# A change to a kernel

A Trainium2 kernel in Tile for eight cores. Each change is traced through the code before it is run; then its result is given, and at the end why.

## The reference

~~~python
import numpy as np
import jax
import jax.numpy as jnp
def _softmax(x, axis=-1):
    return jax.nn.softmax(x, axis=axis)
def _gelu(x):
    return jax.nn.gelu(x, approximate=True)
def _silu(x):
    return jax.nn.silu(x)
def _sigmoid(x):
    return jax.nn.sigmoid(x)
def _layernorm(x, axis=-1, eps=1e-05):
    m = jnp.mean(x, axis=axis, keepdims=True)
    v = jnp.var(x, axis=axis, keepdims=True)
    return (x - m) / jnp.sqrt(v + eps)
def _scatter_add(tgt, idx, src, axis=0):
    return tgt.at[idx].add(src)
def _segment_sum(src, seg, n):
    return jax.ops.segment_sum(src, seg, n)
kernel_name = 'mk_xattn_ffn_d1_seqx_r4_bd3beb'
def setup_float32(seed: int=0):
    np.random.seed(seed)
    _w = jnp.asarray
    def _rec_inputs():
        import jax
        import jax.numpy as jnp
        _rk = jax.random.key(0)
        x = 7.22e-05 + 1 * jax.random.normal(jax.random.fold_in(_rk, 1), (2, 512, 256), jnp.float32)
        _lenS = 512 - jax.random.randint(jax.random.fold_in(_rk, 7), (2,), 0, max(1, 512 // 4) + 1, jnp.int32)
        _lenS2 = 1024 - jax.random.randint(jax.random.fold_in(_rk, 8), (2,), 0, max(1, 1024 // 4) + 1, jnp.int32)
        _ctx_1024P = jax.random.normal(jax.random.fold_in(_rk, 11), (2, 16, 256), jnp.float32)
        _ctx_1024c = jax.random.dirichlet(jax.random.fold_in(_rk, 511), 0.3 * jnp.ones((16,), jnp.float32), (2, 1024))
        _ctx_1024t = jnp.einsum('bsk,bkd->bsd', _ctx_1024c, _ctx_1024P)
        _ctx_1024t = _ctx_1024t * jax.lax.rsqrt(jnp.mean(jnp.square(_ctx_1024t)) + 1e-12) * 0.953939
        ctx_1024 = 4.13588e-05 + 0.999923 * (_ctx_1024t + 0.3 * jax.random.normal(jax.random.fold_in(_rk, 611), (2, 1024, 256), jnp.float32))
        return (x, ctx_1024)
    x, ctx_1024 = _rec_inputs()
    def _L0_xattn_setup():
        import jax, jax.numpy as jnp
        import numpy as np
        B, S, E, H = (4, 512, 256, 16)
        D = E // H
        key = jax.random.key(0)
        ks = jax.random.split(key, 12)
        s_in = 1.0 / np.sqrt(E)
        inp = {'query': jax.random.normal(ks[0], (B, S, E), jnp.float32), 'key': jax.random.normal(ks[1], (B, S, E), jnp.float32), 'value': jax.random.normal(ks[2], (B, S, E), jnp.float32), 'Wq': jax.random.normal(ks[3], (H, E, D), jnp.float32) * s_in, 'bq': jax.random.normal(ks[4], (H, D), jnp.float32) * s_in, 'Wk': jax.random.normal(ks[5], (H, E, D), jnp.float32) * s_in, 'bk': jax.random.normal(ks[6], (H, D), jnp.float32) * s_in, 'Wv': jax.random.normal(ks[7], (H, E, D), jnp.float32) * s_in, 'bv': jax.random.normal(ks[8], (H, D), jnp.float32) * s_in, 'Wo': jax.random.normal(ks[9], (E, E), jnp.float32) * s_in, 'bo': jax.random.normal(ks[10], (E,), jnp.float32) * s_in}
        return inp
    _L0_xattn_all = _L0_xattn_setup()
    _L0_xattn_in = {k: v for k, v in _L0_xattn_all.items() if k in ('Wq', 'bq', 'Wk', 'bk', 'Wv', 'bv', 'Wo', 'bo')}
    del _L0_xattn_all
    def _L0_ffn_setup():
        import math
        import jax, jax.numpy as jnp
        import numpy as np
        TOP_K = 2
        _GELU_C = math.sqrt(2.0 / math.pi)
        def gelu_new(x):
            return 0.5 * x * (1.0 + jnp.tanh(_GELU_C * (x + 0.044715 * x * x * x)))
        key = jax.random.key(0)
        ks = jax.random.split(key, 6)
        B, T, C, E, H = (2, 512, 256, 8, 1024)
        s_in = 1.0 / math.sqrt(C)
        s_hid = 1.0 / math.sqrt(H)
        return {'x': jax.random.normal(ks[0], (B, T, C), dtype=jnp.float32), 'router_w': jax.random.normal(ks[1], (E, C), dtype=jnp.float32) * s_in, 'w_fc': jax.random.normal(ks[2], (E, C, H), dtype=jnp.float32) * s_in, 'b_fc': jax.random.normal(ks[3], (E, H), dtype=jnp.float32) * 0.02, 'w_proj': jax.random.normal(ks[4], (E, H, C), dtype=jnp.float32) * s_hid, 'b_proj': jax.random.normal(ks[5], (E, C), dtype=jnp.float32) * 0.02}
    _L0_ffn_all = _L0_ffn_setup()
    _L0_ffn_in = {k: v for k, v in _L0_ffn_all.items() if k in ('router_w', 'w_fc', 'b_fc', 'w_proj', 'b_proj')}
    del _L0_ffn_all
    return {'x': x, 'ctx_1024': ctx_1024, 'L0_xattn_Wq': _L0_xattn_in['Wq'], 'L0_xattn_bq': _L0_xattn_in['bq'], 'L0_xattn_Wk': _L0_xattn_in['Wk'], 'L0_xattn_bk': _L0_xattn_in['bk'], 'L0_xattn_Wv': _L0_xattn_in['Wv'], 'L0_xattn_bv': _L0_xattn_in['bv'], 'L0_xattn_Wo': _L0_xattn_in['Wo'], 'L0_xattn_bo': _L0_xattn_in['bo'], 'L0_ffn_router_w': _L0_ffn_in['router_w'], 'L0_ffn_w_fc': _L0_ffn_in['w_fc'], 'L0_ffn_b_fc': _L0_ffn_in['b_fc'], 'L0_ffn_w_proj': _L0_ffn_in['w_proj'], 'L0_ffn_b_proj': _L0_ffn_in['b_proj']}
def reference_float32(x, ctx_1024, L0_xattn_Wq, L0_xattn_bq, L0_xattn_Wk, L0_xattn_bk, L0_xattn_Wv, L0_xattn_bv, L0_xattn_Wo, L0_xattn_bo, L0_ffn_router_w, L0_ffn_w_fc, L0_ffn_b_fc, L0_ffn_w_proj, L0_ffn_b_proj):
    import jax
    import jax.numpy as jnp
    def _L0_xattn_ref(query, key, value, Wq, bq, Wk, bk, Wv, bv, Wo, bo):
        import jax, jax.numpy as jnp
        import numpy as np
        B, S, E, H = (4, 512, 256, 16)
        D = E // H
        q = jnp.einsum('bse,hed->bhsd', query, Wq) + bq[None, :, None, :]
        k = jnp.einsum('bse,hed->bhsd', key, Wk) + bk[None, :, None, :]
        v = jnp.einsum('bse,hed->bhsd', value, Wv) + bv[None, :, None, :]
        scale = 1.0 / jnp.sqrt(jnp.asarray(D, q.dtype))
        scores = jnp.einsum('bhsd,bhtd->bhst', q, k) * scale
        weights = jax.nn.softmax(scores, axis=-1)
        attn = jnp.einsum('bhst,bhtd->bhsd', weights, v)
        x = attn.transpose(0, 2, 1, 3).reshape(query.shape[0], query.shape[1], -1)
        return x @ Wo + bo
    def _L0_ffn_ref(x, router_w, w_fc, b_fc, w_proj, b_proj):
        import math
        import jax, jax.numpy as jnp
        import numpy as np
        TOP_K = 2
        _GELU_C = math.sqrt(2.0 / math.pi)
        def gelu_new(x):
            return 0.5 * x * (1.0 + jnp.tanh(_GELU_C * (x + 0.044715 * x * x * x)))
        B, T, C = x.shape
        E = router_w.shape[0]
        N = B * T
        xf = x.reshape(N, C)
        logits = xf @ router_w.T
        probs = jax.nn.softmax(logits, axis=-1)
        topk_probs, topk_idx = jax.lax.top_k(probs, TOP_K)
        topk_probs = topk_probs / jnp.sum(topk_probs, axis=-1, keepdims=True)
        combine = jnp.zeros((N, E), dtype=x.dtype).at[jnp.arange(N)[:, None], topk_idx].add(topk_probs)
        h = gelu_new(jnp.einsum('nc,ech->neh', xf, w_fc) + b_fc)
        out = jnp.einsum('neh,ehc->nec', h, w_proj) + b_proj
        y = jnp.einsum('nec,ne->nc', out, combine)
        return y.reshape(B, T, C)
    x = x + _L0_xattn_ref(_layernorm(x, axis=-1), ctx_1024, ctx_1024, L0_xattn_Wq, L0_xattn_bq, L0_xattn_Wk, L0_xattn_bk, L0_xattn_Wv, L0_xattn_bv, L0_xattn_Wo, L0_xattn_bo)
    x = x + _L0_ffn_ref(_layernorm(x, axis=-1), L0_ffn_router_w, L0_ffn_w_fc, L0_ffn_b_fc, L0_ffn_w_proj, L0_ffn_b_proj)
    return x
_drawn_inputs = setup_float32
def setup_float32(seed=0):
    import zlib
    import numpy as np
    out = dict(_drawn_inputs(seed))
    spreads = {}
    factors = {'L0_xattn_bk': 8.0, 'L0_ffn_b_fc': 6.806, 'L0_ffn_b_proj': 4.464}
    for name, (base, spread) in spreads.items():
        noise = np.random.default_rng([zlib.crc32(name.encode()), seed]).standard_normal(out[name].shape)
        drawn = base * np.exp(spread * noise) if base else spread * noise
        out[name] = jnp.asarray(drawn.astype(out[name].dtype))
    for name, factor in factors.items():
        out[name] = (out[name] * factor).astype(out[name].dtype)
    return out
def setup_inputs():
    return {k: jnp.asarray(v).astype(jnp.bfloat16) for k, v in setup_float32(0).items()}
def reference(**inputs):
    out = reference_float32(**{k: v.astype(jnp.float32) for k, v in inputs.items()})
    return jax.tree.map(lambda v: v.astype(jnp.bfloat16), out)
~~~

## The kernel

This version passes the check below.

~~~python
import numpy as np
from concourse import mybir
import concourse.bass as bass
BF = mybir.dt.bfloat16
F32 = mybir.dt.float32
ALU = mybir.AluOpType
AF = mybir.ActivationFunctionType
AX = mybir.AxisListType
P = 128
HT = 64
ORDER = (
    "idb ln1 masks tc0 xn_ wkc0 w0 wqc0 tb ce00 ce01 tx w1 bc w2 xt k00 q0 tc1 ke00a qbd00 w3 ke00b "
    "w4 wkc1 qbd01 qx0 w5 S0 ce10 ce11 k10 wqc1 X0 k01 ke10 S1 w6 w7 ke01 w8 X1 v3a v3b S2 ve3 S3 X2 "
    "q1 k11 qbd10 sa_p qbd11 qx1 X3 S4 ke11 v0a v0b sa_v X4 S5 ve0 sb_p v1a X5 sb_v v1b S6 ve1 v2a "
    "X6 S7 sr_p v2b sr_v AV0 ve2 X7 AV1 S8 AV2 X8 S9 AV3 AV4 X9 AV5 S10 AV6 X10 AV7 S11 hm8 km00 "
    "km01 km10 km11 c1vA X11 S12 c2pA AV8 c2vA X12 S13 c3pA X13 S14 c3vA AV9 AV10 X14 AV11 S15 AV12 "
    "X15 AV13 bnd_w bnd_p bnd_v c4vA AV14 c5vA c4pA c4wA AV15 fcA0 c1vB fcA4 biA0 c2pB fcA1 biA4 "
    "fcA2 c2vB fcA6 biA1 c3pB biA2 geA0 fcA7 c3vB fcA3 pjA0 biA3 biA6 geA1 c5pA fcA5 c4vB c5wA biA7 "
    "c4pB pjA1 c4wB biA5 geA3 c6pA c5vB fcB0 geA2 c6vA fcB2 biB0 c5pB c6aA fcB1 c6wA c5wB fcB3 cbA0 "
    "biB1 pjA3 cbA1 geB0 biB2 c6pB pjA2 c6vB biB3 c6aB c7pA fcB4 c6wB geB1 c7vA fcB6 cbA2 biB4 c7pB "
    "fcB5 cbA3 fcB7 biB5 pjB0 biB6 geB2 biB7 pjB1 c7vB cbB0 geB3 c8pA pjB2 cbB1 c8vA finA c8pB pjB3 "
    "cbB2 c8vB cbB3 finB ldr"
).split()
SCORE_LIMIT = 80.0
def input_shard_spec():
    return {
        "x": ("core_a", ("core_b", "hbm"), None),
        "ctx_1024": ("core_a", None, None),
    }
def kernel(tc, ins, outs):
    nc = tc.nc
    out = outs[0]
    x_in = ins["x"][0]
    ctx_in = ins["ctx_1024"][0]
    cp = tc.alloc_tile_pool(name="const", bufs=1)
    wp = tc.alloc_tile_pool(name="wts", bufs=1)
    wk = tc.alloc_tile_pool(name="work", bufs=1)
    ep = tc.alloc_tile_pool(name="exps", bufs=8)
    psS = tc.alloc_tile_pool(name="psS", bufs=2, space=bass.MemoryType.PSUM)
    psM = tc.alloc_tile_pool(name="psM", bufs=2, space=bass.MemoryType.PSUM)
    psC = tc.alloc_tile_pool(name="psC", bufs=1, space=bass.MemoryType.PSUM)
    psA = tc.alloc_tile_pool(name="psA", bufs=1, space=bass.MemoryType.PSUM)
    x_sb = wk.tile([P, 256], BF, name="x_sb")
    x_h = wk.tile([HT, 2, 256], BF, name="x_h")
    ctx_sb = wk.tile([P, 8, 256], BF, name="ctx_sb")
    wqr = wp.tile([P, 2, 8, 2, 16], BF, name="wqr")
    wkr = wp.tile([P, 2, 8, 2, 16], BF, name="wkr")
    wq = wp.tile([P, 2, 2, 8, 16], BF, name="wq")
    wkk = wp.tile([P, 2, 2, 8, 16], BF, name="wkk")
    wv = wp.tile([P, 16, 2, 16], BF, name="wv")
    wo = wp.tile([P, 2, 256], BF, name="wo")
    br1 = wp.tile([4, P], BF, name="br1")
    br2 = wp.tile([66, P], BF, name="br2")
    bo = wp.tile([1, 256], BF, name="bo")
    rw = wp.tile([8, 256], BF, name="rw")
    bp = wp.tile([8, 256], BF, name="bp")
    wfc = [wp.tile([P, 2, 1024], BF, name=f"wfc{e}") for e in range(8)]
    wpr = [wp.tile([P, 8, 256], BF, name=f"wpr{e}") for e in range(8)]
    ones1 = cp.tile([1, P], BF, name="ones1")
    mhalf = cp.tile([P, 1], F32, name="mhalf")
    identf = cp.tile([P, P], F32, name="identf")
    identb = cp.tile([P, P], BF, name="identb")
    zz = cp.tile([P, 512], BF, name="zz")
    hmask = cp.tile([P, 4], F32, name="hmask")
    hmask8 = cp.tile([P, 8], F32, name="hmask8")
    junk = cp.tile([P, 1], BF, name="junk")
    v_sb = wk.tile([P, 8, 16, 17], BF, name="v_sb")
    with tc.manual_schedule():
        ctx_v = ctx_in.rearrange("(p t) c -> p t c", p=P)
        wq_v = ins["L0_xattn_Wq"].rearrange("h (p j) d -> p h (j d)", j=2)
        wk_v = ins["L0_xattn_Wk"].rearrange("h (p j) d -> p h (j d)", j=2)
        wo_v = ins["L0_xattn_Wo"].rearrange("(r q d) c -> q r d c", q=2, d=16)
        nc.sync.dma_start(out=x_sb[:], in_=x_in)
        nc.scalar.dma_start(out=ctx_sb[:, 0:4, :], in_=ctx_v[:, 0:4, :])
        nc.sync.dma_start(out=wkr[:, 0], in_=wk_v[:, 0:8])
        nc.scalar.dma_start(out=wqr[:, 0], in_=wq_v[:, 0:8])
        nc.sync.dma_start(out=br1[2:4, :], in_=ins["L0_xattn_bk"].rearrange("(g h) d -> g (h d)", g=2))
        nc.sync.dma_start(out=br1[0:2, :], in_=ins["L0_xattn_bq"].rearrange("(g h) d -> g (h d)", g=2))
        nc.sync.dma_start(out=ctx_sb[:, 4:8, :], in_=ctx_v[:, 4:8, :])
        nc.sync.dma_start(out=wv[:], in_=ins["L0_xattn_Wv"].rearrange("h (p j) d -> p h (j d)", j=2))
        nc.sync.dma_start(out=wkr[:, 1], in_=wk_v[:, 8:16])
        nc.sync.dma_start(out=wqr[:, 1], in_=wq_v[:, 8:16])
        def load_fc(e):
            nc.sync.dma_start(out=wfc[e][:], in_=ins["L0_ffn_w_fc"][e].rearrange("(p j) h -> p j h", j=2))
        load_fc(0)
        nc.sync.dma_start(out=br2[0:64, :], in_=ins["L0_ffn_b_fc"].rearrange("e (k p) -> (e k) p", p=P))
        nc.sync.dma_start(out=br2[64:66, :].rearrange("q (r d) -> q r d", d=16),
                          in_=ins["L0_xattn_bv"].rearrange("(r q) d -> q r d", q=2))
        load_fc(1)
        for q in range(2):
            nc.sync.dma_start(out=wo[:, q, :], in_=wo_v[q])
        nc.sync.dma_start(out=x_h[:], in_=x_in.rearrange("(f p) c -> p f c", f=2))
        nc.sync.dma_start(out=bo[:], in_=ins["L0_xattn_bo"].rearrange("(o c) -> o c", o=1))
        load_fc(2)
        nc.sync.dma_start(out=rw[:], in_=ins["L0_ffn_router_w"][:, :])
        nc.sync.dma_start(out=bp[:], in_=ins["L0_ffn_b_proj"][:, :])
        for e in range(3, 8):
            load_fc(e)
        for e in range(8):
            nc.sync.dma_start(out=wpr[e][:], in_=ins["L0_ffn_w_proj"][e].rearrange("(k p) c -> p k c", p=P))
        nc.gpsimd.memset(identf[:], 0.0)
        nc.gpsimd.affine_select(out=identf[:], in_=identf[:], compare_op=ALU.not_equal, fill=1.0, base=0,
                                pattern=[[-1, P]], channel_multiplier=1)
        nc.vector.memset(zz[:], 0.0)
        nc.scalar.activation(junk[:], zz[:, 0:1], AF.Exp)
        nc.gpsimd.memset(mhalf[:], -0.5)
        nc.vector.memset(ones1[:], 1.0)
        def stats(src, n, name):
            st = wk.tile([n, 6], F32, name=f"st_{name}")
            mv = wk.tile([n, 2], F32, name=f"mv_{name}")
            rs = wk.tile([n, 1], F32, name=f"rs_{name}")
            ve = wk.tile([n, 1], F32, name=f"ve_{name}")
            nc.vector.bn_stats(st[:], src)
            nc.vector.bn_aggr(mv[:], st[:])
            nc.vector.tensor_scalar(ve[:], mv[:, 1:2], 1e-5, None, ALU.add)
            nc.gpsimd.tensor_tensor(rs[:], ve[:], mhalf[0:n, :], ALU.pow)
            return mv, rs
        steps = {}
        def step(f, name=None):
            steps[name or f.__name__] = f
            return f
        nc.gpsimd.memset(v_sb[:, :, :, 16:17], 1.0)
        st1 = {}
        @step
        def idb():
            nc.vector.tensor_copy(identb[:], identf[:])
        @step
        def ln1():
            st1["mv"], st1["rs"] = stats(x_sb[:], P, "a")
        @step
        def masks():
            nc.vector.tensor_reduce(hmask[:], identf[:].rearrange("p (r h d) -> p h r d", r=2, d=16), axis=AX.XY, op=ALU.add)
        def relay(dst, src, g):
            def f():
                nc.gpsimd.tensor_copy(dst[:, g].rearrange("p j h d -> p h j d"), src[:, g])
            return f
        for g in range(2):
            step(relay(wkk, wkr, g), f"wkc{g}")
            step(relay(wq, wqr, g), f"wqc{g}")
        ctxT = wk.tile([P, 2, 8, P], BF, name="ctxT")
        kT = wk.tile([P, 2, 8, P], BF, name="kT")
        qbd = wk.tile([P, 2, 2, 4, HT], BF, name="qbd")
        xn = wk.tile([P, 256], BF, name="xn")
        xnT = wk.tile([P, 2, P], BF, name="xnT")
        bcol1 = wp.tile([P, 4], F32, name="bcol1")
        tpcs = {}
        def ctx_transpose(hf):
            tpc = psS.tile([P, 2, 4, P], BF, name=f"tpc{hf}", tag="s")
            tpcs[hf] = tpc
            for j in range(2):
                for t in range(4):
                    nc.tensor.transpose(tpc[:, j, t, :], ctx_sb[:, hf * 4 + t, j::2], identb[:])
        def ctx_ev(hf, j):
            dst = ctxT[:, j, hf * 4:hf * 4 + 4, :]
            if j == 0:
                nc.scalar.copy(dst, tpcs[hf][:, j])
            else:
                nc.vector.tensor_copy(dst, tpcs[hf][:, j])
        kps, vps = {}, {}
        def k_mm(g, hf):
            kp = psM.tile([P, 4, P], F32, name=f"kp{g}{hf}", tag="m")
            for j in range(2):
                nc.tensor.matmul(kp[:], lhsT=wkk[:, g, j], rhs=ctxT[:, j, hf * 4:hf * 4 + 4, :],
                                 start=(j == 0), stop=(j == 1))
            kps[g, hf] = kp
        def k_ev(g, hf, lo, hi, on_act):
            dst = kT[:, g, hf * 4 + lo:hf * 4 + hi, :]
            src = kps[g, hf][:, lo:hi, :]
            if on_act:
                nc.scalar.activation(dst, src, AF.Identity, bias=bcol1[:, 2 + g:3 + g])
            else:
                nc.vector.tensor_scalar(dst, src, bcol1[:, 2 + g:3 + g], None, ALU.add)
        def v_proj(t2, t):
            if t == 0:
                vps[t2] = psM.tile([P, 2, 256], F32, name=f"vp{t2}", tag="m")
            for j in range(2):
                nc.tensor.matmul(vps[t2][:, t, :], lhsT=ctxT[:, j, t2 * 2 + t, :], rhs=wv[:, :, j, :],
                                 start=(j == 0), stop=(j == 1))
        def v_ev(t2):
            nc.vector.tensor_copy(v_sb[:, t2 * 2:t2 * 2 + 2, :, 0:16],
                                  vps[t2][:].rearrange("p t (h d) -> p t h d", h=16))
        qps = {}
        def q_mm(g):
            qp = psM.tile([P, P], F32, name=f"qp{g}", tag="m")
            for j in range(2):
                nc.tensor.matmul(qp[:], lhsT=wq[:, g, j], rhs=xnT[:, j, :], start=(j == 0), stop=(j == 1))
            qps[g] = qp
        def q_bd(g, hf):
            nc.vector.scalar_tensor_tensor(qbd[:, g, hf],
                                           qps[g][:, hf * HT:hf * HT + HT].unsqueeze(1).to_broadcast([P, 4, HT]),
                                           bcol1[:, g:g + 1], hmask[:].unsqueeze(2).to_broadcast([P, 4, HT]),
                                           ALU.add, ALU.mult)
        units = [(hf, g, tq) for hf in range(2) for g in range(2) for tq in range(4)]
        sps, ess = {}, {}
        avs = {}
        def S(u):
            hf, g, tq = units[u]
            sp = psS.tile([P, 2, 2, 4, HT], F32, name=f"sp{u}", tag="s")
            sps[u] = sp
            for t in range(2):
                for r in range(2):
                    sl = slice(64 * r, 64 * r + 64)
                    nc.tensor.matmul(sp[:, r, t], lhsT=kT[sl, g, tq * 2 + t, :], rhs=qbd[sl, g, hf],
                                     start=True, stop=True)
        def X(u):
            es = ep.tile([P, 2, 2, 4, HT], BF, name=f"es{u}", tag="es")
            ess[u] = es
            nc.scalar.activation(es[:], sps[u][:], AF.Exp, scale=0.25)
        def AV(u):
            hf, g, tq = units[u]
            first = u % 8 == 0
            if first:
                avs[hf] = psA.tile([P, 8, 34], F32, name=f"av{hf}", tag="av")
            av = avs[hf]
            for k in range(8):
                t, i = k // 4, k % 4
                pr = g * 4 + i
                nc.tensor.matmul(av[:, pr, :], lhsT=ess[u][:, i // 2, t, (i % 2) * 2:(i % 2) * 2 + 2, :],
                                 rhs=v_sb[:, tq * 2 + t, 2 * pr:2 * pr + 2, :],
                                 start=(first and k == 0), stop=(u % 8 == 7 and k == 7), skip_group_check=True)
        wtile = psA.tile([P, 512], F32, name="warm", tag="av")
        def warm(n):
            for _ in range(n):
                nc.tensor.matmul(wtile[:], lhsT=zz[:, 0:P], rhs=zz[:], start=True, stop=True)
        warm(6)
        def warm_s():
            nc.tensor.matmul(wtile[:, 0:256], lhsT=zz[:, 0:P], rhs=zz[:, 0:256], start=True, stop=True)
        for i in range(12):
            step(warm_s, f"w{i}")
        @step
        def xn_():
            nc.vector.tensor_scalar(xn[:], x_sb[:], st1["mv"][:, 0:1], st1["rs"][:], ALU.subtract, ALU.mult)
        @step
        def tx():
            st1["tpx"] = psM.tile([P, 2, P], BF, name="tpx1", tag="m")
            for j in range(2):
                nc.tensor.transpose(st1["tpx"][:, j, :], xn[:, j::2], identb[:])
        @step
        def xt():
            nc.vector.tensor_copy(xnT[:], st1["tpx"][:])
        @step
        def tb():
            st1["tpb"] = psC.tile([P, 4], BF, name="tpb", tag="c")
            nc.tensor.transpose(st1["tpb"][:], br1[:], identb[0:4, 0:4])
        @step
        def bc():
            nc.vector.tensor_copy(bcol1[:], st1["tpb"][:])
        for hf in range(2):
            step(lambda hf=hf: ctx_transpose(hf), f"tc{hf}")
            for j in range(2):
                step(lambda hf=hf, j=j: ctx_ev(hf, j), f"ce{hf}{j}")
        for g in range(2):
            step(lambda g=g: q_mm(g), f"q{g}")
            for hf in range(2):
                step(lambda g=g, hf=hf: q_bd(g, hf), f"qbd{g}{hf}")
            for hf in range(2):
                step(lambda g=g, hf=hf: k_mm(g, hf), f"k{g}{hf}")
                if g == 0 and hf == 0:
                    step(lambda: k_ev(0, 0, 0, 2, True), "ke00a")
                    step(lambda: k_ev(0, 0, 2, 4, True), "ke00b")
                else:
                    step(lambda g=g, hf=hf: k_ev(g, hf, 0, 4, False), f"ke{g}{hf}")
        for t2 in range(4):
            for t in range(2):
                step(lambda t2=t2, t=t: v_proj(t2, t), f"v{t2}{'ab'[t]}")
            step(lambda t2=t2: v_ev(t2), f"ve{t2}")
        for u in range(16):
            step(lambda u=u: S(u), f"S{u}")
            step(lambda u=u: X(u), f"X{u}")
            step(lambda u=u: AV(u), f"AV{u}")
        bcol2 = wp.tile([P, 66], F32, name="bcol2")
        rwT = wp.tile([P, 2, 8], F32, name="rwT")
        bvb = wp.tile([P, 2, HT], BF, name="bvb")
        xres = wk.tile([HT, 2, 256], F32, name="xres")
        acc = [wk.tile([P, 256], F32, name=f"acc{hf}") for hf in range(2)]
        fin = wk.tile([P, 256], BF, name="fin")
        side = {}
        @step
        def sa_p():
            side["b2"] = psC.tile([P, 66], BF, name="tpb2", tag="c")
            nc.tensor.transpose(side["b2"][:], br2[:], identb[0:66, 0:66])
        @step
        def sa_v():
            nc.vector.tensor_copy(bcol2[:], side["b2"][:])
            nc.vector.tensor_copy(bvb[:], bcol2[:, 64:66].unsqueeze(2).to_broadcast([P, 2, HT]))
        @step
        def sr_p():
            side["r"] = psC.tile([P, 2, 8], BF, name="tpr", tag="c")
            for j in range(2):
                nc.tensor.transpose(side["r"][:, j, :], rw[:, j::2], identb[0:8, 0:8])
        @step
        def sr_v():
            nc.vector.tensor_copy(rwT[:], side["r"][:])
        @step
        def sb_p():
            bvo = psC.tile([HT, 256], F32, name="bvo", tag="c")
            side["bvo"] = bvo
            nc.tensor.matmul(bvo[:], lhsT=ones1[:, 0:HT], rhs=bo[:], start=True, stop=False)
            for q in range(2):
                nc.tensor.matmul(bvo[:], lhsT=bvb[:, q, :], rhs=wo[:, q, :], start=False, stop=(q == 1))
        @step
        def sb_v():
            for hf in range(2):
                nc.vector.tensor_tensor(xres[:, hf, :], side["bvo"][:], x_h[:, hf, :], ALU.add)
        for hf in range(2):
            nc.gpsimd.memset(acc[hf][HT:P, :], 0.0)
        kmx = wk.tile([P, 2], F32, name="kmx")
        qmx = wk.tile([P, 2], F32, name="qmx")
        prd = wk.tile([P, 2], F32, name="prd")
        safe = wk.tile([1, 1], mybir.dt.int32, name="safe")
        @step
        def hm8():
            nc.vector.tensor_reduce(hmask8[:], identf[:].rearrange("p (h d) -> p h d", d=16), axis=AX.X, op=ALU.add)
        kmq = wk.tile([P, 2, 2], F32, name="kmq")
        for g in range(2):
            for hf in range(2):
                step(lambda g=g, hf=hf: nc.vector.tensor_reduce(kmq[:, g, hf:hf + 1], kT[:, g, hf * 4:hf * 4 + 4, :],
                                                                axis=AX.XY, op=ALU.max, apply_absolute_value=True), f"km{g}{hf}")
            step(lambda g=g: nc.vector.tensor_reduce(qmx[:, g:g + 1], qps[g][:], axis=AX.X, op=ALU.max, apply_absolute_value=True), f"qx{g}")
        @step
        def bnd_w():
            nc.vector.tensor_tensor(kmx[:], kmq[:, :, 0], kmq[:, :, 1], ALU.max)
            nc.vector.scalar_tensor_tensor(prd[:], bcol1[:, 0:2], -1.0, bcol1[:, 0:2], ALU.mult, ALU.max)
            nc.vector.tensor_tensor(qmx[:], qmx[:], prd[:], ALU.add)
            nc.vector.tensor_tensor(prd[:], kmx[:], qmx[:], ALU.mult)
        @step
        def bnd_p():
            side["bnd"] = psC.tile([1, 16], F32, name="bnd", tag="c")
            for g in range(2):
                nc.tensor.matmul(side["bnd"][:, g * 8:g * 8 + 8], lhsT=prd[:, g:g + 1], rhs=hmask8[:], start=True, stop=True)
        @step
        def bnd_v():
            bm = wk.tile([1, 1], F32, name="bm")
            nc.vector.tensor_reduce(bm[:], side["bnd"][:], axis=AX.X, op=ALU.max)
            nc.vector.tensor_scalar(safe[:], bm[:], SCORE_LIMIT / 0.25, None, ALU.is_le)
        @step
        def ldr():
            side["safe"] = nc.values_load(safe[0:1, 0:1], min_val=0, max_val=1)
        xbT = [wk.tile([P, 2, HT], BF, name=f"xbT{hf}") for hf in range(2)]
        csel = [wk.tile([P, 4], F32, name=f"csel{hf}") for hf in range(2)]
        def chain(hf, reg=step, sx="", src=None):
            st = {}
            def c1v():
                av = avs[hf] if src is None else src[hf]
                rden = wk.tile([P, 8, 2], F32, name=f"rden{hf}{sx}")
                at = wk.tile([P, 8, 16], F32, name=f"at{hf}{sx}")
                if src is None:
                    nc.vector.reciprocal(rden[:], av[:, :, 16::17])
                else:
                    nc.vector.reciprocal(rden[:], av[:, :, 16:17].to_broadcast([P, 8, 2]))
                for par in range(2):
                    sl = slice(par * HT, par * HT + HT)
                    o = par * 17 if src is None else 0
                    nc.vector.tensor_tensor(at[sl], av[sl, :, o:o + 16],
                                            rden[sl, :, par:par + 1].to_broadcast([HT, 8, 16]), ALU.mult)
                st["at"] = at
            def c2p():
                st["tpa"] = psC.tile([P, P], F32, name=f"tpa{hf}{sx}", tag="c")
                nc.tensor.transpose(st["tpa"][:], st["at"][:], identf[:])
            def c2v():
                hi = wk.tile([P, 2, HT], BF, name=f"ahi{hf}{sx}")
                lo = wk.tile([P, 2, HT], BF, name=f"alo{hf}{sx}")
                src = st["tpa"][:].rearrange("p (q s) -> p q s", q=2)
                nc.vector.tensor_copy(hi[:], src)
                nc.vector.tensor_tensor(lo[:], src, hi[:], ALU.subtract)
                st["hl"] = (hi, lo)
            def c3p():
                op = psC.tile([HT, 256], F32, name=f"op{hf}{sx}", tag="c")
                k = 0
                for a in st["hl"]:
                    for q in range(2):
                        nc.tensor.matmul(op[:], lhsT=a[:, q, :], rhs=wo[:, q, :], start=(k == 0), stop=(k == 3))
                        k += 1
                st["op"] = op
            def c3v():
                nc.vector.tensor_tensor(acc[hf][0:HT, :], st["op"][:], xres[:, hf, :], ALU.add)
                st["mv"], st["rs"] = stats(acc[hf][0:HT, :], HT, f"b{hf}{sx}")
            def c4v():
                xb = wk.tile([HT, 256], BF, name=f"xb{hf}{sx}")
                nc.vector.tensor_scalar(xb[:], acc[hf][0:HT, :], st["mv"][:, 0:1], st["rs"][:], ALU.subtract, ALU.mult)
                st["xb"] = xb
            def c4p():
                tp = psC.tile([P, 2, HT], BF, name=f"tpxb{hf}{sx}", tag="c")
                for j in range(2):
                    nc.tensor.transpose(tp[:, j, :], st["xb"][:, j::2], identb[0:HT, 0:HT])
                st["tpxb"] = tp
            def c4w():
                nc.vector.tensor_copy(xbT[hf][:], st["tpxb"][:])
            def c5v():
                xf = wk.tile([HT, 256], F32, name=f"xf{hf}{sx}")
                nc.vector.tensor_scalar(xf[:], acc[hf][0:HT, :], st["mv"][:, 0:1], st["rs"][:], ALU.subtract, ALU.mult)
                st["xf"] = xf
            def c5p():
                tp = psC.tile([P, 2, HT], F32, name=f"tpxf{hf}{sx}", tag="c")
                for j in range(2):
                    nc.tensor.transpose(tp[:, j, :], st["xf"][:, j::2], identf[0:HT, 0:HT])
                st["tpxf"] = tp
            def c5w():
                xfT = wk.tile([P, 2, HT], F32, name=f"xfT{hf}{sx}")
                nc.vector.tensor_copy(xfT[:], st["tpxf"][:])
                st["xfT"] = xfT
            def c6p():
                lg = psC.tile([P, 8], F32, name=f"lg{hf}{sx}", tag="c")
                for q in range(2):
                    for j in range(2):
                        nc.tensor.matmul(lg[q * HT:q * HT + HT, :], lhsT=st["xfT"][:, j, :], rhs=rwT[:, j, :],
                                         start=(j == 0), stop=(j == 1))
                st["lg"] = lg
            def c6v():
                l_sb = wk.tile([P, 8], F32, name=f"l_sb{hf}{sx}")
                m8 = wk.tile([P, 8], F32, name=f"m8{hf}{sx}")
                sm = wk.tile([P, 1], F32, name=f"sm{hf}{sx}")
                mk = wk.tile([P, 8], F32, name=f"mk{hf}{sx}")
                nc.vector.tensor_copy(l_sb[:], st["lg"][:])
                nc.vector.max(m8[:], l_sb[:])
                nc.vector.tensor_scalar(sm[:], m8[:, 0:1], m8[:, 1:2], -0.5, ALU.add, ALU.mult)
                nc.vector.tensor_scalar(mk[:], l_sb[:], m8[:, 1:2], 0.5, ALU.is_ge, ALU.mult)
                st.update(l=l_sb, sm=sm, mk=mk)
            def c6a():
                th = wk.tile([P, 8], F32, name=f"th{hf}{sx}")
                nc.scalar.activation(th[:], st["l"][:], AF.Tanh, bias=st["sm"][:])
                st["th"] = th
            def c6w():
                th, mk = st["th"], st["mk"]
                for q in range(2):
                    sl = slice(q * HT, q * HT + HT)
                    nc.vector.scalar_tensor_tensor(csel[hf][sl, :], th[sl, q::2], 1.0, mk[sl, q::2], ALU.add, ALU.mult)
                cm = wk.tile([HT, 8], F32, name=f"cm{hf}{sx}")
                nc.vector.scalar_tensor_tensor(cm[:], th[0:HT, :], 1.0, mk[0:HT, :], ALU.add, ALU.mult)
                st["cm"] = cm
            def c7p():
                st["tpcm"] = psC.tile([8, HT], F32, name=f"tpcm{hf}{sx}", tag="c")
                nc.tensor.transpose(st["tpcm"][:], st["cm"][:], identf[0:HT, 0:HT])
            def c7v():
                st["cmT"] = wk.tile([8, HT], BF, name=f"cmT{hf}{sx}")
                nc.vector.tensor_copy(st["cmT"][:], st["tpcm"][:])
            def c8p():
                st["pb"] = psC.tile([HT, 256], F32, name=f"pb{hf}{sx}", tag="c")
                nc.tensor.matmul(st["pb"][:], lhsT=st["cmT"][:], rhs=bp[:], start=True, stop=True)
            def c8v():
                nc.vector.tensor_tensor(acc[hf][0:HT, :], acc[hf][0:HT, :], st["pb"][:], ALU.add)
            for f in (c1v, c2p, c2v, c3p, c3v, c4v, c4p, c4w, c5v, c5p, c5w, c6p, c6v, c6a, c6w, c7p, c7v, c8p, c8v):
                reg(f, f"{f.__name__}{'AB'[hf]}")
        gls, hbs, hps, yps = {}, {}, {}, {}
        def fc_mm(dst, hf, e):
            for k in range(8):
                for j in range(2):
                    nc.tensor.matmul(dst[:, k, :], lhsT=wfc[e][:, j, k * P:(k + 1) * P],
                                     rhs=xbT[hf][:, j, :], start=(j == 0), stop=(j == 1))
        cfg = dict(early=4, sx="")
        def fc(hf, e):
            if hf == 0 and e < cfg["early"]:
                hp = psM.tile([P, 8, HT], F32, name=f"hq{hf}{e}{cfg['sx']}", tag="m")
                hps[hf, e] = hp[:]
            elif e % 2 == 0:
                hp = psS.tile([P, 16, HT], F32, name=f"hp{hf}{e}{cfg['sx']}", tag="s")
                hps[hf, e], hps[hf, e + 1] = hp[:, 0:8, :], hp[:, 8:16, :]
            fc_mm(hps[hf, e], hf, e)
        def bias(hf, e):
            pr = e // 2
            if e % 2 == 0:
                hbs[hf, pr] = ep.tile([P, 16, HT], BF, name=f"hb{hf}{pr}{cfg['sx']}", tag="hb")
            nc.vector.tensor_tensor(hbs[hf, pr][:, (e % 2) * 8:(e % 2) * 8 + 8, :], hps[hf, e],
                                    bcol2[:, e * 8:e * 8 + 8].unsqueeze(2).to_broadcast([P, 8, HT]), ALU.add)
        def gelu(hf, pr):
            gl = ep.tile([P, 16, HT], BF, name=f"gl{hf}{pr}{cfg['sx']}", tag="gl")
            nc.scalar.activation(gl[:], hbs[hf, pr][:], AF.Gelu_apprx_tanh)
            gls[hf, pr] = gl
        def proj(hf, pr):
            yp = psM.tile([P, 256], F32, name=f"yp{hf}{pr}{cfg['sx']}", tag="m")
            yps[hf, pr] = yp
            gl = gls[hf, pr]
            for k in range(8):
                for q in range(2):
                    nc.tensor.matmul(yp[q * HT:q * HT + HT, :], lhsT=gl[:, q * 8 + k, :], rhs=wpr[2 * pr + q][:, k, :],
                                     start=(k == 0), stop=(k == 7), skip_group_check=True)
        def comb(hf, pr):
            nc.vector.scalar_tensor_tensor(acc[hf][:], yps[hf, pr][:], csel[hf][:, pr:pr + 1], acc[hf][:],
                                           ALU.mult, ALU.add)
        def finish(hf):
            nc.vector.tensor_tensor(fin[hf * HT:hf * HT + HT, :], acc[hf][0:HT, :], acc[hf][HT:P, :], ALU.add)
        for hf in range(2):
            chain(hf)
            n = "AB"[hf]
            for e in range(8):
                step(lambda hf=hf, e=e: fc(hf, e), f"fc{n}{e}")
                step(lambda hf=hf, e=e: bias(hf, e), f"bi{n}{e}")
            for pr in range(4):
                step(lambda hf=hf, pr=pr: gelu(hf, pr), f"ge{n}{pr}")
                step(lambda hf=hf, pr=pr: proj(hf, pr), f"pj{n}{pr}")
                step(lambda hf=hf, pr=pr: comb(hf, pr), f"cb{n}{pr}")
            step(lambda hf=hf: finish(hf), f"fin{n}")
        for name in ORDER:
            steps[name]()
    with tc.If(side["safe"] == 0):
        avm = {}
        for hf in range(2):
            avm[hf] = psA.tile([P, 8, 17], F32, name=f"avm{hf}", tag="av")
            for h in range(16):
                g, r, h4 = h // 8, (h // 4) % 2, h % 4
                pr, par = h // 2, h % 2
                rs = slice(64 * r, 64 * r + 64)
                sc = psS.tile([HT, 8, P], F32, name=f"sc{hf}{h}", tag="s")
                for t4 in range(2):
                    nc.tensor.matmul(sc[:, t4 * 4:t4 * 4 + 4, :], lhsT=qbd[rs, g, hf, h4, :],
                                     rhs=kT[rs, g, t4 * 4:t4 * 4 + 4, :], start=True, stop=True)
                rmx = wk.tile([HT, 1], F32, name=f"rmx{hf}{h}", tag="rmx")
                nc.vector.tensor_reduce(rmx[:], sc[:], axis=AX.XY, op=ALU.max)
                nc.vector.tensor_scalar(rmx[:], rmx[:], -0.25, None, ALU.mult)
                em = ep.tile([HT, 8, P], BF, name=f"em{hf}{h}", tag="em", bufs=2)
                nc.scalar.activation(em[:], sc[:], AF.Exp, scale=0.25, bias=rmx[:])
                emt_p = psM.tile([P, 8, HT], BF, name=f"emtp{hf}{h}", tag="m")
                for t in range(8):
                    nc.tensor.transpose(emt_p[:, t, :], em[:, t, :], identb[0:HT, 0:HT])
                emt = ep.tile([P, 8, HT], BF, name=f"emt{hf}{h}", tag="emt", bufs=2)
                nc.vector.tensor_copy(emt[:], emt_p[:])
                for t in range(8):
                    nc.tensor.matmul(avm[hf][par * HT:par * HT + HT, pr, :], lhsT=emt[:, t, :], rhs=v_sb[:, t, h, :],
                                     start=(pr == 0 and t == 0), stop=(pr == 7 and t == 7), skip_group_check=True)
            again = {}
            chain(hf, lambda f, n: again.__setitem__(n, f), "m", avm)
            for f in again.values():
                f()
        cfg.update(early=0, sx="m")
        for hf in range(2):
            for pr in range(4):
                for e in (2 * pr, 2 * pr + 1):
                    fc(hf, e)
                    bias(hf, e)
                gelu(hf, pr)
                proj(hf, pr)
                comb(hf, pr)
            finish(hf)
    every = wk.tile([P, 8, 256], BF, name="every")
    with tc.collective(replica_groups=[list(range(8))], shared_outs=[every[:]], sems=1) as cc:
        (recv,) = cc.sems
        cc.remote_dma_broadcast_einops(every[:], fin[:], remote_sem=recv, repeat="R p f -> S p R f")
        cc.wait_inc(recv, 16, acquire=[every[:]])
    out_v = out[:, :, :].flatten_outer_dims().rearrange("(r p) c -> p r c", p=P)
    nc.sync.dma_start(out=out_v, in_=every[:])
    for p in (psA, psC, psM, psS, ep, wk, wp, cp):
        p.release()
~~~

## The check

Each version is built for the chip and then run in the instruction-level simulator with its race detector on. The run must end, and the outputs must be finite and agree with the reference within bounds. A version can fail by a data race, a semaphore race, a deadlock, NaN or inf, wrong values, a read of memory that it has not written, or a refusal by the build. The simulator fills memory that was never written with NaN and refuses most reads of bytes that still belong to an earlier tile. Tile gives a tile its slot at its first write; tiles of one tag take their slots in the order in which the code first writes them, while other ready work may be reordered; a deadlock over slots is found when the kernel is built.

## Change 1, to the kernel above

~~~diff
--- before.py
+++ after.py
@@ -21,7 +21,7 @@
     "fcB5 cbA3 fcB7 biB5 pjB0 biB6 geB2 biB7 pjB1 c7vB cbB0 geB3 c8pA pjB2 cbB1 c8vA finA c8pB pjB3 "
     "cbB2 c8vB cbB3 finB ldr"
 ).split()
-SCORE_LIMIT = 80.0
+SCORE_LIMIT = 1.0
 def input_shard_spec():
     return {
         "x": ("core_a", ("core_b", "hbm"), None),
~~~

### Trace

1. The diff has one hunk: `SCORE_LIMIT = 80.0` becomes `1.0`. The constant is read only in `bnd_v`, as `SCORE_LIMIT / 0.25`, so the threshold moves from 320 to 4. No tile, bank, tag or semaphore is altered. `safe` feeds `ldr` and `tc.If(side["safe"] == 0)`.

2. Does `safe` change value? `bnd_w` forms prd = kmx * (max|q| before bias + |bq|) per row. `bnd_p` multiplies by `hmask8`, summing 16 rows per head, and `bnd_v` takes the largest of 16 heads. Keys have spread near 1 plus a bias of spread 8/16 = 0.5, so the maximum over 1024 keys is about 3 to 4. Queries are layernormed rows times weights of spread 1/16, with a maximum near 3. One row gives about 10 and a head about 150 to 250. That probably lies below 320 and is far above 4. So `is_le` gives 0 and the conditional body runs on every core.

3. Are the body's scores right? For h = 13: g = 1, r = 1, h4 = 1, `rs` = 64:128. `hmask` is 1 where (p % 64)//16 equals h4, so `qbd[rs, 1, hf, 1, :]` keeps rows 80 to 95, which is head 8 + 5 = 13. Each matmul writes [64, 512] F32, one 2 KiB bank; `sc` takes two banks, as the earlier `sp` tiles of tag "s" did. The exponent is 0.25*sc - 0.25*max, never above 0 apart from rounding, so overflow is ruled out.

4. Is `avm` accumulated correctly? `em[:, t, :]` is [64, 128], transposed to [128, 64], then multiplied by `v_sb[:, t, h, :]`, 17 columns with the ones column last. start is set at pr = 0, t = 0, once for h = 0 on partitions 0-63 and once for h = 1 on 64-127. The Trainium skill's PSUM page says the start matmul clears written-bits over the bank on the quadrants it writes. So head 2 at t = 0 finds clear bits in columns 17 to 33 and overwrites, and t = 1..7 add. Head 15 ends the group at pr = 7. The two halves use different quadrants, so neither start disturbs the other.

5. Does a slot cycle or stale read arise? `avm[0]` is read by `c1v` inside the same hf trip, before `avm[1]` is first written in the single "av" slot. `c1v` with `src` set reads column 16 as the denominator and columns 0:16 as numerators on each half; these are all written columns. `cfg` early = 0 gives pairs in "s" tiles of [P, 16, 64] F32, 4096 bytes; fc(hf, 1) uses the half saved by fc(hf, 0). No fault shows here.

6. Is every carried accumulator restarted? `chain` in the body runs `c3v`, which writes `acc[hf][0:HT, :]` from `op` and `xres`. That resets rows 0-63. `c8v` then adds the projection bias to the same rows.

7. Who resets rows 64-127? The only line is `nc.gpsimd.memset(acc[hf][HT:P, :], 0.0)`, issued once before the `ORDER` loop. In the main part cbA0..cbA3 and cbB0..cbB3 run `comb`, which updates `acc[hf][:]` on all 128 rows. With q = 1, `yp[64:128]` is odd expert 2*pr+1 and `csel` there holds odd-expert weights. After finA and finB, rows 64-127 hold the odd experts' sum, call it O.

8. Body, hf = 0, pr = 0: `comb` reads rows 64-127 already equal to O and adds expert 1. After pr = 3 they hold the old O plus a fresh O, about 2*O. `finish(0)` adds this to rows 0-63, so `fin` is residual + even + 2*odd. hf = 1 repeats it. `finish` rewrites all of `fin`, and the broadcast sends that.

9. Size: hidden activations after gelu of a spread near 1 have rms about 0.6, and `w_proj` has spread 1/32 over 1024 rows, giving an expert output near 0.6. Top-2 weights sum to 1, so a token with one odd expert is off by about 0.3, and with two by about 0.4 or more. About three quarters of tokens choose at least one odd expert. That is far beyond bf16 rounding for outputs of order 1.

10. Weighing: the branch is taken with certainty, and the odd-expert sum is doubled on every schedule. All values stay finite and written, and accesses to `acc` are ordered through Tile's dependencies. No race, hang or build refusal was found, and the body was already built with the earlier constant. The expected failure is wrong values.

Verdict before the run: it gives wrong values (chance of passing: 4 in 100).

### Result

The version gave wrong values.

~~~text
AssertionError: relative error 3.353214e-01 > 2e-2
assert 0.3353213526580799 < 0.02
~~~

## Trying a fix

Steps 7 and 8 found it: the check's relative error 3.353214e-01, against a bound of 2e-2, is the odd experts' sum counted twice in `acc[hf][HT:P, :]`. The conditional body must zero those rows before its own `comb` calls; placed there, the main schedule stays untouched.

~~~diff
--- before.py
+++ after.py
@@ -522,4 +522,6 @@
             for f in again.values():
                 f()
+        for hf in range(2):
+            nc.gpsimd.memset(acc[hf][HT:P, :], 0.0)
         cfg.update(early=0, sx="m")
         for hf in range(2):
~~~

Rows 64-127 start from zero again, while `c3v` already restarts rows 0-63, so `finish` adds each expert once. The two memsets take no new tile, and Tile orders them after the reads of `finA` and `finB` and before the body's `comb`. `csel`, `xbT` and `fin` are rewritten whole. What remains is a second numerical slip in the body's attention that the doubled sum hid; the indices of heads and columns recounted above speak against it. Chance of passing: 93 in 100.

The patched version passed the check.

The run confirms that zeroing rows 64 to 127 inside the body brings the output within the bound; the patched version was not run on a chip. The patch cures the fault and keeps the lower `SCORE_LIMIT`, giving up nothing of the change. The memset could as well stand in the body's first `hf` loop, before `avm[hf]` is passed to `chain`. The run does not show how many cores took the branch.

## Why change 1 failed

The rule comes from the code: a tile into which a pass adds up a fresh sum must be reset, before each pass, over all the partitions that the pass adds to. In the passing kernel the lines were the same; the larger limit left the branch untaken for these inputs, so the one early memset served the only pass that ran. A chip taking the branch would do the same arithmetic and give wrong output.

The trace in hindsight. Steps 6 to 8 decided it, and they hold. Step 2's head bound of "about 150 to 250" and step 9's error of about 0.3 to 0.4 per token are rough estimates from the printed input spreads. No printed number gives the bound; the runs only place it at most at the old threshold on every core and above the new one on at least one. The failure shows that the branch ran, and the patched version, differing only by the memset, shows that the rest of the body is right to within the check, which bears out steps 3 to 5.

To carry over. When a changed threshold makes a redo branch run after the main path, check for every tile that the branch updates in place, over all its partitions, which line resets it inside the branch.
